# A change to a kernel

A Trainium2 kernel in Tile for eight cores. Each change is traced through the code before it is run; then its result is given, and at the end why.

## The inputs

From the reference program:

~~~python
kernel_name = 'mk_rec_standalone_d1_rec_r8_585824'
_drawn_inputs = setup_float32
def setup_float32(seed: int=0):
    np.random.seed(seed)
    _w = jnp.asarray
    def _rec_inputs():
        import jax
        import jax.numpy as jnp
        _rk = jax.random.key(0)
        r_x = -0.000154596 + 0.999967 * jax.random.normal(jax.random.fold_in(_rk, 1), (2048, 64, 128), jnp.float32)
        return r_x
    r_x = _rec_inputs()
    def _L0_rec_setup():
        import jax, jax.numpy as jnp
        import numpy as np
        B, F, E = (2048, 64, 128)
        ATT_D, HEADS = (32, 4)
        def _split_heads(t):
            b, f, _ = t.shape
            return t.reshape(b, f, HEADS, ATT_D).transpose(2, 0, 1, 3)
        key = jax.random.key(0)
        k0, k1, k2, k3, k4 = jax.random.split(key, 5)
        return {'x': jax.random.normal(k0, (B, F, E), dtype=jnp.float32), 'W_query': jax.random.normal(k1, (E, ATT_D * HEADS), dtype=jnp.float32) * 0.05, 'W_key': jax.random.normal(k2, (E, ATT_D * HEADS), dtype=jnp.float32) * 0.05, 'W_value': jax.random.normal(k3, (E, ATT_D * HEADS), dtype=jnp.float32) * 0.05, 'W_res': jax.random.normal(k4, (E, ATT_D * HEADS), dtype=jnp.float32) * 0.05}
    _L0_rec_all = _L0_rec_setup()
    _L0_rec_in = {k: v for k, v in _L0_rec_all.items() if k in ('W_query', 'W_key', 'W_value', 'W_res')}
    del _L0_rec_all
    return {'r_x': r_x, 'L0_rec_W_query': _L0_rec_in['W_query'], 'L0_rec_W_key': _L0_rec_in['W_key'], 'L0_rec_W_value': _L0_rec_in['W_value'], 'L0_rec_W_res': _L0_rec_in['W_res']}
def setup_float32(seed=0):
    import zlib
    import numpy as np
    out = dict(_drawn_inputs(seed))
    spreads = {}
    factors = {}
    for name, (base, spread) in spreads.items():
        noise = np.random.default_rng([zlib.crc32(name.encode()), seed]).standard_normal(out[name].shape)
        drawn = base * np.exp(spread * noise) if base else spread * noise
        out[name] = jnp.asarray(drawn.astype(out[name].dtype))
    for name, factor in factors.items():
        out[name] = (out[name] * factor).astype(out[name].dtype)
    return out
def setup_inputs():
    return {k: jnp.asarray(v).astype(jnp.bfloat16) for k, v in setup_float32(0).items()}
~~~

## The kernel

This version passes the check below.

~~~python
from concourse import bass, mybir
from concourse.libnrt import ArmIdentity
from concourse.kernels.custom_comms.operand import get_peer_info
from concourse.masks import make_identity
BF = mybir.dt.bfloat16
F32 = mybir.dt.float32
ACT = mybir.ActivationFunctionType
ALU = mybir.AluOpType
ENG = mybir.EngineType
NG = 16
NU = 2 * NG
CH = [[u] for u in range(NU)]
NC = len(CH)
CHUNK_OF = {u: c for c, us in enumerate(CH) for u in us}
S = 16
XPRE = 4
LAG = 5
NCR = (NC - S) // 2
_pa = {}
def peer(a, b):
    if not _pa:
        for k in range(128):
            arm = ArmIdentity(k, n=128)
            _pa[arm.logical] = arm.pa
    return get_peer_info(_pa[a], _pa[b])
def input_shard_spec():
    return {}
def kernel(tc, ins, outs):
    nc = tc.nc
    x, out = ins["r_x"], outs[0]
    ws = [ins["L0_rec_W_" + n] for n in ("query", "key", "value", "res")]
    xf = x.rearrange("(r g b) f e -> r g (b f) e", r=8, g=NG)
    of = out.rearrange("(r g b) f e -> r g (b f) e", r=8, g=NG)
    def dst(r, ci):
        us = CH[ci]
        m0 = 2 * (us[0] % 2)
        return of[r, us[0] // 2].rearrange("(m p two) e -> p m (two e)", m=4, two=2)[:, m0 : m0 + 2 * len(us)]
    with (
        tc.sbuf_pool(name="recv", bufs=1) as rp,
        tc.sbuf_pool(name="const", bufs=1) as cp,
        tc.sbuf_pool(name="xin", bufs=16) as xp,
        tc.sbuf_pool(name="work", bufs=2) as wp,
        tc.psum_pool(name="mm", bufs=1) as mmp,
        tc.psum_pool(name="sp", bufs=1) as spp,
        tc.psum_pool(name="op", bufs=1) as opp,
    ):
        recv = rp.tile([128, 7, S, 512], BF, name="recv")
        w = cp.tile([128, 4, 128], BF, name="w")
        xs = [xp.tile([128, 8, 128], BF, name="xs") for _ in range(NG)]
        def load(rank, g, sl=slice(0, 4), after=None):
            d = nc.sync.dma_start(xs[g][:].rearrange("p (m t) e -> p m (t e)", t=2)[:, sl],
                              xf[rank, g].rearrange("(m p two) e -> p m (two e)", m=4, two=2)[:, sl])
            if after is not None:
                tc.add_manual_dep(d.ins, after.ins.name, mybir.DependencyInfo(mybir.DependencyClass.Sync, mybir.DependencyReason.DATA),
                                  reason="pace the loads")
        for arm in tc.SwitchCoreId([ENG.SP], n=128):
            rank = arm.logical % 8
            load(rank, 0, slice(0, 2))
            for i in range(4):
                nc.sync.dma_start(w[:, i, :], ws[i][:, :])
            load(rank, 0, slice(2, 4))
            load(rank, 1)
            load(rank, 2)
        for arm in tc.SwitchCoreId([ENG.SP], n=128):
            rank = arm.logical % 8
            for g in range(3, NG if rank == 0 else XPRE):
                load(rank, g)
        ident = cp.tile([128, 128], BF, name="ident")
        make_identity(nc, ident[:])
        mask = cp.tile([128, 2], F32, name="mask")
        nc.vector.memset(mask[:], 0.0)
        for h in range(4):
            nc.vector.memset(mask[32 * h : 32 * h + 32, h % 2 : h % 2 + 1], 1.0)
        vbds = []
        for i in range(3):
            vb = cp.tile([128, 2, 16, 33], BF, name=f"vbd{i}")
            nc.gpsimd.memset(vb[:], 0.0)
            nc.gpsimd.memset(vb[0:64, 0, :, 32:33], 1.0)
            nc.gpsimd.memset(vb[64:128, 1, :, 32:33], 1.0)
            vbds.append(vb)
        r_all = cp.tile([128, NU, 2, 8], F32, name="r_all")
        okf = cp.tile([128, 8], F32, name="okf")
        nc.vector.memset(okf[:], 1.0)
        okv = cp.tile([128, 1], F32, name="okv")
        ones = cp.tile([128, 1], BF, name="ones")
        nc.vector.memset(ones[:], 1.0)
        xts, qs, ks, vs, es, os_, rps, sps, vps, ops, t1s, xps, pace, q0s = ({} for _ in range(14))
        def T(i):
            xtp = mmp.tile([128, 4, 128], BF, name="xtp", tag="ta")
            for s in range(4):
                nc.tensor.transpose(xtp[:, s, :], xs[i // 2][:, 4 * (i % 2) + s, :], ident[:])
            xps[i] = xtp
        def TE(i):
            xt = wp.tile([128, 2, 128, 2], BF, name="xt", bufs=6)
            xtp = xps[i]
            nc.scalar.copy(xt[:].rearrange("p m c t -> p m t c"), xtp[:].rearrange("p (m t) c -> p m t c", t=2))
            xts[i] = xt
        def Q(i):
            ps = mmp.tile([128, 512], F32, name="psq", tag="tb")
            nc.tensor.matmul(ps[:], w[:, 0, :], xts[i][:].rearrange("p m c t -> p (m c t)"), start=True, stop=True)
            q0 = wp.tile([128, 512], BF, name="q0")
            nc.scalar.copy(q0[:], ps[:])
            q0s[i] = q0
        def QM(i, h2):
            if h2 == 0:
                qs[i] = wp.tile([128, 2, 2, 4, 64], BF, name="q")
            nc.vector.tensor_scalar(qs[i][:, h2].rearrange("p m c q -> p (m c q)"), q0s[i][:], mask[:, h2 : h2 + 1], None,
                                    op0=ALU.mult)
        def QM0(i):
            QM(i, 0)
        def QM1(i):
            QM(i, 1)
        def K(i):
            ps = mmp.tile([128, 512], F32, name="psk", tag="tc_")
            nc.tensor.matmul(ps[:], w[:, 1, :], xts[i][:].rearrange("p m c t -> p (m c t)"), start=True, stop=True)
            k = wp.tile([128, 2, 4, 64], BF, name="k")
            nc.scalar.copy(k[:].rearrange("p m c q -> p (m c q)"), ps[:])
            ks[i] = k
        def V(i):
            ps = mmp.tile([128, 512], F32, name="psv", tag="ta")
            for c in range(4):
                for b in range(2):
                    nc.tensor.matmul(ps[64 * b : 64 * b + 64, c * 128 : (c + 1) * 128],
                                     xts[i][:, b, c * 32 : (c + 1) * 32, :].rearrange("p j t -> p (j t)"),
                                     w[:, 2, :], start=True, stop=True)
            vps[i] = ps
        def VE(i):
            v = wp.tile([128, 16, 32], BF, name="v")
            ps = vps[i]
            nc.vector.tensor_copy(v[:].rearrange("p a d -> p (a d)"), ps[:])
            vb = vbds[i % 3]
            nc.gpsimd.tensor_copy(vb[0:64, 0, :, 0:32], v[0:64])
            nc.gpsimd.tensor_copy(vb[64:128, 1, :, 0:32], v[64:128])
        def SC(i):
            sp = spp.tile([128, 2, 512], F32, name="sp")
            q, k = qs[i], ks[i]
            for c in range(4):
                for b in range(2):
                    for hp in range(2):
                        rows = slice(64 * hp, 64 * hp + 64)
                        nc.tensor.matmul(
                            sp[64 * b : 64 * b + 64, hp, c * 128 : c * 128 + 128],
                            k[rows, b, c, :],
                            q[rows, :, b, c, :].rearrange("p h (j t) -> p h t j", t=2),
                            start=True, stop=True)
            e = wp.tile([128, 2, 4, 2, 2, 32], BF, name="e")
            nc.scalar.activation(e[:].rearrange("p a c h t j -> p (a c h t j)"),
                                 sp[:].rearrange("p h c -> p (h c)"), ACT.Exp)
            es[i] = e
        def R(i):
            ps = mmp.tile([128, 2, 2, 128], F32, name="psr", tag="td")
            for b in range(2):
                for t in range(2):
                    nc.tensor.matmul(ps[:, t, b, :], xts[i][:, b, :, t], w[:, 3, :], start=True, stop=True)
            rps[i] = ps
        def AV(i):
            op = opp.tile([128, 2, 512], F32, name="op")
            opv = op[:, :, 0:264].rearrange("p t (b h d) -> p t b h d", b=2, h=4)
            e, vb = es[i], vbds[i % 3]
            for t in range(2):
                for h in range(4):
                    for c in range(4):
                        nc.tensor.matmul(
                            opv[32 * c : 32 * c + 32, t, :, h, :],
                            e[:, h // 2, c, h % 2, t, :],
                            vb[:, :, c * 4 + h, :],
                            start=True, stop=True, tile_position=(0, 32 * c))
            ops[i] = op[:, :, 0:264].rearrange("p t (a d) -> p t a d", d=33)
        def F0(i):
            nc.vector.reciprocal(r_all[:, i], ops[i][:, :, :, 32])
        def F1(i):
            t1 = wp.tile([128, 2, 8, 32], F32, name="t1")
            nc.vector.tensor_tensor(t1[:], ops[i][:, :, :, 0:32], r_all[:, i].unsqueeze(3).broadcast_to([128, 2, 8, 32]), op=ALU.mult)
            t1s[i] = t1
        def F2(i):
            ci = CHUNK_OF[i]
            os_[ci] = wp.tile([128, 2, 2, 128], BF, name="o1", bufs=6)
            nc.vector.tensor_tensor(
                os_[ci][:].rearrange("p b t c -> p t b c"),
                t1s[i][:].rearrange("p t (b h) d -> p t b (h d)", b=2),
                rps[i][:], op=ALU.add)
        def F3(i):
            of_ = os_[CHUNK_OF[i]][:].rearrange("p m t c -> p (m t c)")
            pace[CHUNK_OF[i]] = nc.vector.tensor_scalar(of_, of_, 0.0, None, op0=ALU.max)
        def exact_unit(xst, u, dst_ap):
            xtp = mmp.tile([128, 4, 128], BF, name="xtp", tag="ta")
            for s in range(4):
                nc.tensor.transpose(xtp[:, s, :], xst[:, 4 * u + s, :], ident[:])
            xt = wp.tile([128, 2, 128, 2], BF, name="xt", bufs=6)
            nc.vector.tensor_copy(xt[:].rearrange("p m c t -> p m t c"), xtp[:].rearrange("p (m t) c -> p m t c", t=2))
            xts["x"] = xt
            Q("x")
            QM0("x")
            QM1("x")
            K("x")
            q, k, vb = qs["x"], ks["x"], vbds[u]
            ps = mmp.tile([128, 512], F32, name="psv", tag="ta")
            for c in range(4):
                for b in range(2):
                    nc.tensor.matmul(ps[64 * b : 64 * b + 64, c * 128 : (c + 1) * 128],
                                     xt[:, b, c * 32 : (c + 1) * 32, :].rearrange("p j t -> p (j t)"),
                                     w[:, 2, :], start=True, stop=True)
            v = wp.tile([128, 16, 32], BF, name="v")
            nc.vector.tensor_copy(v[:].rearrange("p a d -> p (a d)"), ps[:])
            nc.gpsimd.tensor_copy(vb[0:64, 0, :, 0:32], v[0:64])
            nc.gpsimd.tensor_copy(vb[64:128, 1, :, 0:32], v[64:128])
            sq = spp.tile([128, 2, 512], F32, name="sp")
            for c in range(4):
                for b in range(2):
                    for h2 in range(2):
                        for hp in range(2):
                            rows = slice(64 * hp, 64 * hp + 64)
                            c0 = c * 128 + h2 * 64
                            nc.tensor.matmul(sq[64 * b : 64 * b + 64, hp, c0 : c0 + 64], q[rows, h2, b, c, :], k[rows, b, c, :],
                                             start=True, stop=True)
            mx = wp.tile([128, 16], F32, name="mx", bufs=1)
            sqv = sq[:].rearrange("p a (n k) -> p (a n) k", k=64)
            nc.vector.tensor_reduce(mx[:], sqv, axis=mybir.AxisListType.X, op=ALU.max)
            sh = wp.tile([128, 16, 64], F32, name="sh", bufs=1)
            nc.vector.tensor_tensor(sh[:], sqv, mx[:].unsqueeze(2).broadcast_to([128, 16, 64]), op=ALU.subtract)
            pr = wp.tile([128, 16, 64], BF, name="pr", bufs=1)
            nc.scalar.activation(pr[:], sh[:], ACT.Exp)
            pt = spp.tile([128, 2, 512], F32, name="sp")
            for n in range(16):
                for b in range(2):
                    nc.tensor.matmul(pt[64 * b : 64 * b + 64, n // 8, (n % 8) * 64 : (n % 8) * 64 + 64], pr[:, n, :],
                                     ident[:, 64 * b : 64 * b + 64], start=True, stop=True)
            e = wp.tile([128, 2, 4, 2, 32, 2], BF, name="e")
            nc.scalar.copy(e[:].rearrange("p a c h j t -> p (a c h j t)"), pt[:].rearrange("p h c -> p (h c)"))
            R("x")
            op = opp.tile([128, 2, 512], F32, name="op")
            opv = op[:, :, 0:264].rearrange("p t (b h d) -> p t b h d", b=2, h=4)
            for t in range(2):
                for h in range(4):
                    for c in range(4):
                        nc.tensor.matmul(opv[32 * c : 32 * c + 32, t, :, h, :], e[:, h // 2, c, h % 2, :, t],
                                         vb[:, :, c * 4 + h, :], start=True, stop=True, tile_position=(0, 32 * c))
            op8 = op[:, :, 0:264].rearrange("p t (a d) -> p t a d", d=33)
            rz = wp.tile([128, 2, 8], F32, name="rz", bufs=1)
            nc.vector.reciprocal(rz[:], op8[:, :, :, 32])
            t1 = wp.tile([128, 2, 8, 32], F32, name="t1")
            nc.vector.tensor_tensor(t1[:], op8[:, :, :, 0:32], rz[:].unsqueeze(3).broadcast_to([128, 2, 8, 32]), op=ALU.mult)
            o = wp.tile([128, 2, 2, 128], BF, name="o1", bufs=6)
            nc.vector.tensor_tensor(o[:].rearrange("p b t c -> p t b c"),
                                    t1[:].rearrange("p t (b h) d -> p t b (h d)", b=2), rps["x"][:], op=ALU.add)
            of_ = o[:].rearrange("p m t c -> p (m t c)")
            nc.vector.tensor_scalar(of_, of_, 0.0, None, op0=ALU.max)
            nc.sync.dma_start(dst_ap[:, 2 * u : 2 * u + 2], o[:].rearrange("p m t c -> p m (t c)"))
        def credit(cc, credits, base, k):
            for r in range(1, 8):
                p = peer(base, base + r)
                cc.remote_sem_update(credits[k], pid=p.peer_pid, routing_id=p.peer_routing_id,
                                     dma_engine_mask=p.peer_dma_mask & -p.peer_dma_mask,
                                     release=[recv[:, r - 1, 2 * k % S : 2 * k % S + 2, :]])
        def send(cc, credits, ci):
            o = os_[ci]
            n = 512 * len(CH[ci])
            for arm in tc.SwitchCoreId([ENG.Pool, ENG.SP], n=128):
                rank = arm.logical % 8
                base = arm.logical - rank
                if rank == 0:
                    nc.sync.dma_start(dst(0, ci), o[:].rearrange("p m t c -> p m (t c)"))
                    tot = sum(bin(peer(base + r, base).peer_dma_mask).count("1") for r in range(1, 8))
                    cc.wait_inc(cc.sems[ci], tot, acquire=[recv[:, :, ci % S, 0:n]])
                    m0 = 2 * (ci % 2)
                    for m in range(2):
                        nc.sync.dma_start(
                            of[1:8, ci // 2].rearrange("r (m p two) e -> m p r (two e)", m=4, two=2)[m0 + m],
                            recv[:, :, ci % S, 256 * m : 256 * m + 256])
                    k = (ci - LAG) // 2
                    if ci % 2 == 1 and 0 <= k < NCR:
                        credit(cc, credits, base, k)
                else:
                    if ci >= S and ci % 2 == 0:
                        cc.wait_inc(credits[(ci - S) // 2], 1, block_collective=True)
                    if ci % 2 == 0 and ci // 2 + XPRE < NG:
                        load(rank, ci // 2 + XPRE, after=pace[ci])
                    p = peer(arm.logical, base)
                    cc.remote_dma(recv[:, rank - 1, ci % S, 0:n], o[:].rearrange("p m t c -> p (m t c)"),
                                  remote_sem=cc.sems[ci], pid=p.peer_pid, routing_id=p.peer_routing_id,
                                  dma_engine_mask=p.peer_dma_mask)
        with tc.collective(replica_groups=[list(range(8))], shared_outs=[recv[:], okf[:]], sems=NC + NCR + 1) as cc:
            credits = cc.sems[NC : NC + NCR]
            oksem = cc.sems[NC + NCR]
            with tc.manual_schedule(engines={ENG.PE, ENG.Activation, ENG.DVE, ENG.Pool}):
                done = {}
                def run(f, i):
                    if 0 <= i < NU and (f, i) not in done:
                        done[f, i] = 1
                        f(i)
                def fin(i):
                    run(F3, i)
                    ci = CHUNK_OF.get(i)
                    if ci is not None and CH[ci][-1] == i and ("s", i) not in done:
                        done["s", i] = 1
                        send(cc, credits, ci)
                for i in range(-3, NU + 2):
                    run(AV, i - 1)
                    run(F0, i - 1)
                    run(SC, i)
                    run(V, i + 1)
                    run(VE, i + 1)
                    run(F1, i - 1)
                    run(R, i - 1)
                    run(Q, i + 2)
                    run(K, i + 2)
                    run(QM0, i + 1)
                    run(T, i + 3)
                    run(TE, i + 3)
                    run(F2, i - 1)
                    run(QM1, i + 1)
                    fin(i - 1)
                rf = r_all[:].rearrange("p u t a -> p (u t a)")
                lo = wp.tile([128, NU * 16], F32, name="lo", bufs=1)
                nc.vector.tensor_scalar(lo[:], rf, 1e-24, None, op0=ALU.is_gt)
                nc.vector.scalar_tensor_tensor(lo[:], rf, 1e24, lo[:], op0=ALU.is_lt, op1=ALU.mult)
                nc.vector.tensor_reduce(okv[:], lo[:], axis=mybir.AxisListType.X, op=ALU.min)
            for arm in tc.SwitchCoreId([ENG.Pool, ENG.SP], n=128):
                rank = arm.logical % 8
                base = arm.logical - rank
                if rank == 0:
                    tot = sum(bin(peer(base + r, base).peer_dma_mask).count("1") for r in range(1, 8))
                    cc.wait_inc(oksem, tot, acquire=[okf[:]])
                else:
                    p = peer(arm.logical, base)
                    cc.remote_dma(okf[:, rank : rank + 1], okv[:], remote_sem=oksem, pid=p.peer_pid,
                                  routing_id=p.peer_routing_id, dma_engine_mask=p.peer_dma_mask)
        okb = cp.tile([128, 1], BF, name="okb")
        okm = cp.tile([128, 1], F32, name="okm")
        nc.vector.tensor_reduce(okm[:], okf[:], axis=mybir.AxisListType.X, op=ALU.min)
        nc.vector.tensor_tensor(okb[:], okm[:], okv[:], op=ALU.mult)
        okp = mmp.tile([1, 1], F32, name="okp", tag="tb")
        nc.tensor.matmul(okp[:], okb[:], ones[:], start=True, stop=True)
        oki = cp.tile([1, 1], mybir.dt.int32, name="oki")
        nc.vector.tensor_copy(oki[:], okp[:])
        okr = nc.values_load(oki[0:1, 0:1], min_val=0, max_val=128)
        with tc.If(okr < 128):
            xg = x.rearrange("(g b) f e -> g (b f) e", b=16)
            og = out.rearrange("(g b) f e -> g (b f) e", b=16)
            with tc.For_i(0, 8 * NG, 1) as gi:
                xst = xp.tile([128, 8, 128], BF, name="xs")
                nc.sync.dma_start(xst[:].rearrange("p (m t) e -> p m (t e)", t=2),
                                  xg[bass.ds(gi, 1)].rearrange("o (m p two) e -> p (o m) (two e)", m=4, two=2))
                for u in range(2):
                    exact_unit(xst, u, og[bass.ds(gi, 1)].rearrange("o (m p two) e -> p (o m) (two e)", m=4, two=2))
~~~

## The check

Each version is built for the chip and then run in the instruction-level simulator with its race detector on. The run must end, and the outputs must be finite and agree with the reference within bounds. A version can fail by a data race, a semaphore race, a deadlock, NaN or inf, wrong values, a read of memory that it has not written, or a refusal by the build. The simulator fills memory that was never written with NaN and refuses most reads of bytes that still belong to an earlier tile. Tile gives a tile its slot at its first write; tiles of one tag take their slots in the order in which the code first writes them, while other ready work may be reordered; a deadlock over slots is found when the kernel is built.

## Change 1, to the kernel above

~~~diff
--- before.py
+++ after.py
@@ -23,6 +23,45 @@
             arm = ArmIdentity(k, n=128)
             _pa[arm.logical] = arm.pa
     return get_peer_info(_pa[a], _pa[b])
+ORDER = """
+W.4 T.0.0 W.2 TE.0.A Q.0.1 K.0.2 QB.0.A QA.0.D T.1.3 KE.0.A V.0.0 TE.1.D T.2.1 VE.0.A S.0 TE.2.D Q.1.2 VB.0
+EX.0 T.3.3 QB.1.D Q.2.0 R.0.1 QA.1.A QE.2.D AV.0 TE.3.A K.1.2 F0.0 QM0.2 V.1.0 KE.1.A F1.0 Q.3.3 VE.1.A QM1.2
+S.1 F2.0 QE.3.A T.4.2 VB.1 R.1.0 EX.1 K.2.3 F3.0 QM0.3 V.2.1 QM1.3 KE.2.A VE.2.D AV.1 TE.4.A S.2 F0.1 VB.2
+F1.1 T.5.3 EX.2 Q.4.1 R.2.2 F2.1 QE.4.A AV.2 F3.1 TE.5.A K.3.0 F0.2 V.3.1 QM0.4 KE.3.A F1.2 Q.5.3 VE.3.A S.3
+QM1.4 QE.5.A F2.2 T.6.0 VB.3 R.3.1 EX.3 K.4.3 F3.2 V.4.2 QM0.5 QM1.5 KE.4.A VE.4.D AV.3 TE.6.A S.4 F0.3 VB.4
+F1.3 T.7.3 EX.4 Q.6.2 R.4.0 F2.3 QE.6.A AV.4 F3.3 TE.7.A K.5.1 F0.4 V.5.2 QM0.6 KE.5.A F1.4 Q.7.3 VE.5.A S.5
+QM1.6 QE.7.A F2.4 T.8.1 VB.5 R.5.2 EX.5 K.6.3 F3.4 V.6.0 QM0.7 QM1.7 KE.6.A VE.6.D AV.5 TE.8.A S.6 F0.5 VB.6
+F1.5 T.9.3 EX.6 Q.8.0 R.6.1 F2.5 QE.8.A AV.6 F3.5 TE.9.A K.7.2 F0.6 V.7.0 QM0.8 KE.7.A F1.6 Q.9.3 VE.7.A S.7
+QM1.8 QE.9.A F2.6 T.10.2 VB.7 R.7.0 EX.7 K.8.3 F3.6 V.8.1 QM0.9 QM1.9 KE.8.A VE.8.D AV.7 TE.10.A S.8 F0.7 VB.8
+F1.7 T.11.3 EX.8 Q.10.1 R.8.2 F2.7 QE.10.A AV.8 F3.7 TE.11.A K.9.0 F0.8 V.9.1 QM0.10 KE.9.A F1.8 Q.11.3 VE.9.A
+S.9 QM1.10 QE.11.A F2.8 T.12.0 VB.9 R.9.1 EX.9 K.10.3 F3.8 V.10.2 QM0.11 QM1.11 KE.10.A VE.10.D AV.9 TE.12.A
+S.10 F0.9 VB.10 F1.9 T.13.3 EX.10 Q.12.2 R.10.0 F2.9 QE.12.A AV.10 F3.9 TE.13.A K.11.1 F0.10 V.11.2 QM0.12
+KE.11.A F1.10 Q.13.3 VE.11.A S.11 QM1.12 QE.13.A F2.10 T.14.1 VB.11 R.11.2 EX.11 K.12.3 F3.10 V.12.0 QM0.13
+QM1.13 KE.12.A VE.12.D AV.11 TE.14.A S.12 F0.11 VB.12 F1.11 T.15.3 EX.12 Q.14.0 R.12.1 F2.11 QE.14.A AV.12
+F3.11 TE.15.A K.13.2 F0.12 V.13.0 QM0.14 KE.13.A F1.12 Q.15.3 VE.13.A S.13 QM1.14 QE.15.A F2.12 T.16.2 VB.13
+R.13.0 EX.13 K.14.3 F3.12 V.14.1 QM0.15 QM1.15 KE.14.A VE.14.D AV.13 TE.16.A S.14 F0.13 VB.14 F1.13 T.17.3
+EX.14 Q.16.1 R.14.2 F2.13 QE.16.A AV.14 F3.13 TE.17.A K.15.0 F0.14 V.15.1 QM0.16 KE.15.A F1.14 Q.17.3 VE.15.A
+S.15 QM1.16 QE.17.A F2.14 T.18.0 VB.15 R.15.1 EX.15 K.16.3 F3.14 V.16.2 QM0.17 QM1.17 KE.16.A VE.16.D AV.15
+TE.18.A S.16 F0.15 VB.16 F1.15 T.19.3 EX.16 Q.18.2 R.16.0 F2.15 QE.18.A AV.16 F3.15 TE.19.A K.17.1 F0.16
+V.17.2 QM0.18 KE.17.A F1.16 Q.19.3 VE.17.A S.17 QM1.18 QE.19.A F2.16 T.20.1 VB.17 R.17.2 EX.17 K.18.3 F3.16
+V.18.0 QM0.19 QM1.19 KE.18.A VE.18.D AV.17 TE.20.A S.18 F0.17 VB.18 F1.17 T.21.3 EX.18 Q.20.0 R.18.1 F2.17
+QE.20.A AV.18 F3.17 TE.21.A K.19.2 F0.18 V.19.0 QM0.20 KE.19.A F1.18 Q.21.3 VE.19.A S.19 QM1.20 QE.21.A F2.18
+T.22.2 VB.19 R.19.0 EX.19 K.20.3 F3.18 V.20.1 QM0.21 QM1.21 KE.20.A VE.20.D AV.19 TE.22.A S.20 F0.19 VB.20
+F1.19 T.23.3 EX.20 Q.22.1 R.20.2 F2.19 QE.22.A AV.20 F3.19 TE.23.A K.21.0 F0.20 V.21.1 QM0.22 KE.21.A F1.20
+Q.23.3 VE.21.A S.21 QM1.22 QE.23.A F2.20 T.24.0 VB.21 R.21.1 EX.21 K.22.3 F3.20 V.22.2 QM0.23 QM1.23 KE.22.A
+VE.22.D AV.21 TE.24.A S.22 F0.21 VB.22 F1.21 T.25.3 EX.22 Q.24.2 R.22.0 F2.21 QE.24.A AV.22 F3.21 TE.25.A
+K.23.1 F0.22 V.23.2 QM0.24 KE.23.A F1.22 Q.25.3 VE.23.A S.23 QM1.24 QE.25.A F2.22 T.26.1 VB.23 R.23.2 EX.23
+K.24.3 F3.22 V.24.0 QM0.25 QM1.25 KE.24.A VE.24.D AV.23 TE.26.A S.24 F0.23 VB.24 F1.23 T.27.3 EX.24 Q.26.0
+R.24.1 F2.23 QE.26.A AV.24 F3.23 TE.27.A K.25.2 F0.24 V.25.0 QM0.26 KE.25.A F1.24 Q.27.3 VE.25.A S.25 QM1.26
+QE.27.A F2.24 T.28.2 VB.25 R.25.0 EX.25 K.26.3 F3.24 V.26.1 QM0.27 QM1.27 KE.26.A VE.26.D AV.25 TE.28.A S.26
+F0.25 VB.26 F1.25 T.29.3 EX.26 Q.28.1 R.26.2 F2.25 QE.28.A AV.26 F3.25 TE.29.A K.27.0 F0.26 V.27.1 QM0.28
+KE.27.A F1.26 Q.29.3 VE.27.A S.27 QM1.28 QE.29.A F2.26 T.30.0 VB.27 R.27.1 EX.27 K.28.3 F3.26 V.28.2 QM0.29
+QM1.29 KE.28.A VE.28.D AV.27 TE.30.A S.28 F0.27 VB.28 F1.27 T.31.3 EX.28 Q.30.2 R.28.0 F2.27 QE.30.A AV.28
+F3.27 TE.31.A K.29.1 F0.28 V.29.2 QM0.30 KE.29.A F1.28 Q.31.3 VE.29.A S.29 QM1.30 QE.31.A F2.28 R.29.1 VB.29
+K.30.2 EX.29 V.30.3 F3.28 QM0.31 R.30.0 VE.30.D KE.30.A AV.29 QM1.31 VB.30 S.30 F0.29 F1.29 K.31.3 EX.30
+V.31.2 F2.29 KE.31.A AV.30 F3.29 VE.31.A R.31.1 F0.30 S.31 F1.30 VB.31 EX.31 F2.30 F3.30 AV.31 F0.31 F1.31
+F2.31 F3.31
+""".split()
 def input_shard_spec():
     return {}
 def kernel(tc, ins, outs):
@@ -65,6 +104,8 @@
             rank = arm.logical % 8
             for g in range(3, NG if rank == 0 else XPRE):
                 load(rank, g)
+        zero = cp.tile([128, 512], BF, name="zero")
+        nc.vector.memset(zero[:], 0.0)
         ident = cp.tile([128, 128], BF, name="ident")
         make_identity(nc, ident[:])
         mask = cp.tile([128, 2], F32, name="mask")
@@ -84,75 +125,79 @@
         okv = cp.tile([128, 1], F32, name="okv")
         ones = cp.tile([128, 1], BF, name="ones")
         nc.vector.memset(ones[:], 1.0)
-        xts, qs, ks, vs, es, os_, rps, sps, vps, ops, t1s, xps, pace, q0s = ({} for _ in range(14))
-        def T(i):
-            xtp = mmp.tile([128, 4, 128], BF, name="xtp", tag="ta")
+        xts, qs, ks, vs, es, os_, rps, sps, vps, ops, t1s, xps, pace, q0s, qps, kps = ({} for _ in range(16))
+        def T(i, slot=0):
+            xps[i] = mmp.tile([128, 4, 128], BF, name="xtp", tag=f"m{slot}")
             for s in range(4):
-                nc.tensor.transpose(xtp[:, s, :], xs[i // 2][:, 4 * (i % 2) + s, :], ident[:])
-            xps[i] = xtp
-        def TE(i):
-            xt = wp.tile([128, 2, 128, 2], BF, name="xt", bufs=6)
-            xtp = xps[i]
-            nc.scalar.copy(xt[:].rearrange("p m c t -> p m t c"), xtp[:].rearrange("p (m t) c -> p m t c", t=2))
-            xts[i] = xt
-        def Q(i):
-            ps = mmp.tile([128, 512], F32, name="psq", tag="tb")
-            nc.tensor.matmul(ps[:], w[:, 0, :], xts[i][:].rearrange("p m c t -> p (m c t)"), start=True, stop=True)
-            q0 = wp.tile([128, 512], BF, name="q0")
-            nc.scalar.copy(q0[:], ps[:])
-            q0s[i] = q0
-        def QM(i, h2):
-            if h2 == 0:
-                qs[i] = wp.tile([128, 2, 2, 4, 64], BF, name="q")
-            nc.vector.tensor_scalar(qs[i][:, h2].rearrange("p m c q -> p (m c q)"), q0s[i][:], mask[:, h2 : h2 + 1], None,
-                                    op0=ALU.mult)
+                nc.tensor.transpose(xps[i][:, s, :], xs[i // 2][:, 4 * (i % 2) + s, :], ident[:])
+        def copy(eng, dst, src):
+            (nc.vector.tensor_copy if eng == "D" else nc.scalar.copy)(dst, src)
+        def TE(i, eng="A"):
+            xts[i] = wp.tile([128, 2, 128, 2], BF, name="xt", bufs=8)
+            copy(eng, xts[i][:].rearrange("p m c t -> p m t c"), xps[i][:].rearrange("p (m t) c -> p m t c", t=2))
+        def Q(i, slot=1):
+            qps[i] = mmp.tile([128, 512], F32, name="psq", tag=f"m{slot}")
+            nc.tensor.matmul(qps[i][:], w[:, 0, :], xts[i][:].rearrange("p m c t -> p (m c t)"), start=True, stop=True)
+        def QE(i, eng="A"):
+            q0s[i] = wp.tile([128, 512], BF, name="q0", bufs=3)
+            copy(eng, q0s[i][:], qps[i][:])
+        def masked(i, h2, eng, src):
+            if i not in qs or qs[i] is None:
+                qs[i] = wp.tile([128, 2, 2, 4, 64], BF, name="q", bufs=4)
+            q = qs[i][:, h2].rearrange("p m c q -> p (m c q)")
+            if eng == "A":
+                nc.scalar.activation(q, src, ACT.Copy, scale=mask[:, h2 : h2 + 1])
+            else:
+                nc.vector.tensor_scalar(q, src, mask[:, h2 : h2 + 1], None, op0=ALU.mult)
+        def QA(i, eng):
+            masked(i, 0, eng, qps[i][:])
+        def QB(i, eng):
+            masked(i, 1, eng, qps[i][:])
         def QM0(i):
-            QM(i, 0)
+            masked(i, 0, "D", q0s[i][:])
         def QM1(i):
-            QM(i, 1)
-        def K(i):
-            ps = mmp.tile([128, 512], F32, name="psk", tag="tc_")
-            nc.tensor.matmul(ps[:], w[:, 1, :], xts[i][:].rearrange("p m c t -> p (m c t)"), start=True, stop=True)
-            k = wp.tile([128, 2, 4, 64], BF, name="k")
-            nc.scalar.copy(k[:].rearrange("p m c q -> p (m c q)"), ps[:])
-            ks[i] = k
-        def V(i):
-            ps = mmp.tile([128, 512], F32, name="psv", tag="ta")
+            masked(i, 1, "D", q0s[i][:])
+        def K(i, slot=2):
+            kps[i] = mmp.tile([128, 512], F32, name="psk", tag=f"m{slot}")
+            nc.tensor.matmul(kps[i][:], w[:, 1, :], xts[i][:].rearrange("p m c t -> p (m c t)"), start=True, stop=True)
+        def KE(i, eng="A"):
+            ks[i] = wp.tile([128, 2, 4, 64], BF, name="k", bufs=4)
+            copy(eng, ks[i][:].rearrange("p m c q -> p (m c q)"), kps[i][:])
+        def V(i, slot=0):
+            vps[i] = mmp.tile([128, 512], F32, name="psv", tag=f"m{slot}")
             for c in range(4):
                 for b in range(2):
-                    nc.tensor.matmul(ps[64 * b : 64 * b + 64, c * 128 : (c + 1) * 128],
+                    nc.tensor.matmul(vps[i][64 * b : 64 * b + 64, c * 128 : (c + 1) * 128],
                                      xts[i][:, b, c * 32 : (c + 1) * 32, :].rearrange("p j t -> p (j t)"),
                                      w[:, 2, :], start=True, stop=True)
-            vps[i] = ps
-        def VE(i):
-            v = wp.tile([128, 16, 32], BF, name="v")
-            ps = vps[i]
-            nc.vector.tensor_copy(v[:].rearrange("p a d -> p (a d)"), ps[:])
-            vb = vbds[i % 3]
-            nc.gpsimd.tensor_copy(vb[0:64, 0, :, 0:32], v[0:64])
-            nc.gpsimd.tensor_copy(vb[64:128, 1, :, 0:32], v[64:128])
-        def SC(i):
-            sp = spp.tile([128, 2, 512], F32, name="sp")
+        def VE(i, eng="D"):
+            vs[i] = wp.tile([128, 16, 32], BF, name="v", bufs=3)
+            copy(eng, vs[i][:].rearrange("p a d -> p (a d)"), vps[i][:])
+        def VB(i, j=None):
+            vb = vbds[i % 3 if j is None else j]
+            nc.gpsimd.tensor_copy(vb[0:64, 0, :, 0:32], vs[i][0:64])
+            nc.gpsimd.tensor_copy(vb[64:128, 1, :, 0:32], vs[i][64:128])
+        def S_(i):
+            sps[i] = spp.tile([128, 2, 512], F32, name="sp")
             q, k = qs[i], ks[i]
             for c in range(4):
                 for b in range(2):
                     for hp in range(2):
                         rows = slice(64 * hp, 64 * hp + 64)
                         nc.tensor.matmul(
-                            sp[64 * b : 64 * b + 64, hp, c * 128 : c * 128 + 128],
+                            sps[i][64 * b : 64 * b + 64, hp, c * 128 : c * 128 + 128],
                             k[rows, b, c, :],
                             q[rows, :, b, c, :].rearrange("p h (j t) -> p h t j", t=2),
                             start=True, stop=True)
-            e = wp.tile([128, 2, 4, 2, 2, 32], BF, name="e")
-            nc.scalar.activation(e[:].rearrange("p a c h t j -> p (a c h t j)"),
-                                 sp[:].rearrange("p h c -> p (h c)"), ACT.Exp)
-            es[i] = e
-        def R(i):
-            ps = mmp.tile([128, 2, 2, 128], F32, name="psr", tag="td")
+        def EX(i):
+            es[i] = wp.tile([128, 2, 4, 2, 2, 32], BF, name="e", bufs=3)
+            nc.scalar.activation(es[i][:].rearrange("p a c h t j -> p (a c h t j)"),
+                                 sps[i][:].rearrange("p h c -> p (h c)"), ACT.Exp)
+        def R(i, slot=3):
+            rps[i] = mmp.tile([128, 2, 2, 128], F32, name="psr", tag=f"m{slot}")
             for b in range(2):
                 for t in range(2):
-                    nc.tensor.matmul(ps[:, t, b, :], xts[i][:, b, :, t], w[:, 3, :], start=True, stop=True)
-            rps[i] = ps
+                    nc.tensor.matmul(rps[i][:, t, b, :], xts[i][:, b, :, t], w[:, 3, :], start=True, stop=True)
         def AV(i):
             op = opp.tile([128, 2, 512], F32, name="op")
             opv = op[:, :, 0:264].rearrange("p t (b h d) -> p t b h d", b=2, h=4)
@@ -173,34 +218,40 @@
             nc.vector.tensor_tensor(t1[:], ops[i][:, :, :, 0:32], r_all[:, i].unsqueeze(3).broadcast_to([128, 2, 8, 32]), op=ALU.mult)
             t1s[i] = t1
         def F2(i):
-            ci = CHUNK_OF[i]
-            os_[ci] = wp.tile([128, 2, 2, 128], BF, name="o1", bufs=6)
+            os_[i] = wp.tile([128, 2, 2, 128], BF, name="o1", bufs=6)
             nc.vector.tensor_tensor(
-                os_[ci][:].rearrange("p b t c -> p t b c"),
+                os_[i][:].rearrange("p b t c -> p t b c"),
                 t1s[i][:].rearrange("p t (b h) d -> p t b (h d)", b=2),
                 rps[i][:], op=ALU.add)
         def F3(i):
-            of_ = os_[CHUNK_OF[i]][:].rearrange("p m t c -> p (m t c)")
-            pace[CHUNK_OF[i]] = nc.vector.tensor_scalar(of_, of_, 0.0, None, op0=ALU.max)
+            of_ = os_[i][:].rearrange("p m t c -> p (m t c)")
+            pace[i] = nc.vector.tensor_scalar(of_, of_, 0.0, None, op0=ALU.max)
+        def W(n):
+            warm = opp.tile([128, 2, 512], F32, name="op")
+            for _ in range(n):
+                nc.tensor.matmul(warm[:, 0, :], zero[:, 0:128], zero[:], start=True, stop=True)
         def exact_unit(xst, u, dst_ap):
-            xtp = mmp.tile([128, 4, 128], BF, name="xtp", tag="ta")
+            xtp = mmp.tile([128, 4, 128], BF, name="xtp", tag="td" if i in (1, 2) else "ta")
             for s in range(4):
                 nc.tensor.transpose(xtp[:, s, :], xst[:, 4 * u + s, :], ident[:])
-            xt = wp.tile([128, 2, 128, 2], BF, name="xt", bufs=6)
+            xt = wp.tile([128, 2, 128, 2], BF, name="xt", bufs=8)
             nc.vector.tensor_copy(xt[:].rearrange("p m c t -> p m t c"), xtp[:].rearrange("p (m t) c -> p m t c", t=2))
             xts["x"] = xt
+            qs["x"] = None
             Q("x")
+            QE("x")
             QM0("x")
             QM1("x")
             K("x")
+            KE("x")
             q, k, vb = qs["x"], ks["x"], vbds[u]
-            ps = mmp.tile([128, 512], F32, name="psv", tag="ta")
+            ps = mmp.tile([128, 512], F32, name="psv", tag="m0")
             for c in range(4):
                 for b in range(2):
                     nc.tensor.matmul(ps[64 * b : 64 * b + 64, c * 128 : (c + 1) * 128],
                                      xt[:, b, c * 32 : (c + 1) * 32, :].rearrange("p j t -> p (j t)"),
                                      w[:, 2, :], start=True, stop=True)
-            v = wp.tile([128, 16, 32], BF, name="v")
+            v = wp.tile([128, 16, 32], BF, name="v", bufs=3)
             nc.vector.tensor_copy(v[:].rearrange("p a d -> p (a d)"), ps[:])
             nc.gpsimd.tensor_copy(vb[0:64, 0, :, 0:32], v[0:64])
             nc.gpsimd.tensor_copy(vb[64:128, 1, :, 0:32], v[64:128])
@@ -225,7 +276,7 @@
                 for b in range(2):
                     nc.tensor.matmul(pt[64 * b : 64 * b + 64, n // 8, (n % 8) * 64 : (n % 8) * 64 + 64], pr[:, n, :],
                                      ident[:, 64 * b : 64 * b + 64], start=True, stop=True)
-            e = wp.tile([128, 2, 4, 2, 32, 2], BF, name="e")
+            e = wp.tile([128, 2, 4, 2, 32, 2], BF, name="e", bufs=3)
             nc.scalar.copy(e[:].rearrange("p a c h j t -> p (a c h j t)"), pt[:].rearrange("p h c -> p (h c)"))
             R("x")
             op = opp.tile([128, 2, 512], F32, name="op")
@@ -283,33 +334,13 @@
             credits = cc.sems[NC : NC + NCR]
             oksem = cc.sems[NC + NCR]
             with tc.manual_schedule(engines={ENG.PE, ENG.Activation, ENG.DVE, ENG.Pool}):
-                done = {}
-                def run(f, i):
-                    if 0 <= i < NU and (f, i) not in done:
-                        done[f, i] = 1
-                        f(i)
-                def fin(i):
-                    run(F3, i)
-                    ci = CHUNK_OF.get(i)
-                    if ci is not None and CH[ci][-1] == i and ("s", i) not in done:
-                        done["s", i] = 1
-                        send(cc, credits, ci)
-                for i in range(-3, NU + 2):
-                    run(AV, i - 1)
-                    run(F0, i - 1)
-                    run(SC, i)
-                    run(V, i + 1)
-                    run(VE, i + 1)
-                    run(F1, i - 1)
-                    run(R, i - 1)
-                    run(Q, i + 2)
-                    run(K, i + 2)
-                    run(QM0, i + 1)
-                    run(T, i + 3)
-                    run(TE, i + 3)
-                    run(F2, i - 1)
-                    run(QM1, i + 1)
-                    fin(i - 1)
+                fns = dict(T=T, TE=TE, Q=Q, QE=QE, QA=QA, QB=QB, QM0=QM0, QM1=QM1, K=K, KE=KE, V=V, VE=VE, VB=VB, S=S_, EX=EX,
+                           R=R, AV=AV, F0=F0, F1=F1, F2=F2, F3=F3, W=W)
+                for step in ORDER:
+                    f, i, *arg = step.split(".")
+                    fns[f](int(i), *arg)
+                    if f == "F3":
+                        send(cc, credits, int(i))
                 rf = r_all[:].rearrange("p u t a -> p (u t a)")
                 lo = wp.tile([128, NU * 16], F32, name="lo", bufs=1)
                 nc.vector.tensor_scalar(lo[:], rf, 1e-24, None, op0=ALU.is_gt)
@@ -329,7 +360,7 @@
         okm = cp.tile([128, 1], F32, name="okm")
         nc.vector.tensor_reduce(okm[:], okf[:], axis=mybir.AxisListType.X, op=ALU.min)
         nc.vector.tensor_tensor(okb[:], okm[:], okv[:], op=ALU.mult)
-        okp = mmp.tile([1, 1], F32, name="okp", tag="tb")
+        okp = mmp.tile([1, 1], F32, name="okp", tag="m1")
         nc.tensor.matmul(okp[:], okb[:], ones[:], start=True, stop=True)
         oki = cp.tile([1, 1], mybir.dt.int32, name="oki")
         nc.vector.tensor_copy(oki[:], okp[:])
~~~

### Trace

1. The diff, hunk by hunk.
   - `ORDER`: a string of steps, `name.unit[.slot or engine]`.
   - `zero`: [128, 512] BF in pool `const`, set to 0.0 on VectorE.
   - Stage functions: PSUM tags `ta`, `tb`, `tc_`, `td` of pool `mm` become `m0` to `m3`, chosen by `slot`. Evacuations become separate steps (`TE`, `QE`, `QA`, `QB`, `KE`, `VE`, `EX`), and `VB` takes over the GpSimd copies. More `bufs`: xt 8, q0 3, q 4, k 4, v 3, e 3.
   - `F2`, `F3`: `os_` and `pace` are keyed by unit. `W` is new and writes tag `op`.
   - `exact_unit`: `xtp` takes `tag="td" if i in (1, 2) else "ta"`; `psv` takes `m0`; `QE` and `KE` calls are added, with `qs["x"] = None`; bufs of xt, v and e follow.
   - The driver runs `ORDER` and calls `send` after each `F3`.
   - `okp` moves from `tb` to `m1`.

2. Step parsing. `f, i, *arg = step.split(".")` gives for "T.0.0" `T(0, "0")`, tag `m0`; for "QB.0.A" `QB(0, "A")`; for "S.0" `S_(0)`; for "W.4" four warm matmuls. Default slots are integers, and `f"m{slot}"` gives the same names. `i` stays a string in `kernel`'s scope; after the last step, "F3.31", it is "31".

3. Is `W` legal? `zero[:, 0:128]` and `zero[:]` are BF in SBUF, written by the memset. The output `warm[:, 0, :]` is 512 fp32, one bank, with `start=True`. Nothing reads `warm`; AV.0 is the next `op` tile and overwrites the columns it later reads. Legal.

4. Slot rotation over the first trips.
   - T.0 m0, read by TE.0; V.0 takes m0 next, after TE.0.
   - Q.0 m1, read by QB.0 and QA.0; T.2 takes m1 after both.
   - K.0 m2, read by KE.0; Q.1 takes m2 later.
   - T.1 m3, read by TE.1; T.3 takes m3 later.
   - R.0 m1, after TE.2; F2.0 reads it before V.2 takes m1.
   - Q.1 m2: QB.1 and QA.1 both precede K.1 on m2.
   - Q.2 m0 after VE.0; QE.2 precedes V.1 on m0.
   Each old tile has had its last reader listed before the new first write. No cycle in the prologue.

5. A middle trip, units 15 and 16. T.16 m2 is read by TE.16. K.14 is m3, read by KE.14 before T.17 m3. Q.16 m1 comes after F2.13 has read R.13... correction: R.13 is m0, V.14 is m1 and VE.14 precedes Q.16 m1. R.14 m2 comes after TE.16, and F2.14 precedes V.16 m2. V.15 m1 comes after QE.16. These close.

6. The tail. R.29 m1, K.30 m2, V.30 m3, R.30 m0: F2.28 has read R.28 (m0) before R.30. K.31 m3 follows VE.30; V.31 m2 follows KE.30; R.31 m1 follows F2.29. Closes. `okp` on m1 is one fp32 element, after F2.31 has read R.31.

7. Are the masked forms right? QB.0 uses `ACT.Copy` with `scale=mask[:, 1:2]`; the Trainium skill's ScalarE page allows a [128,1] per-partition scale and PSUM input. QA.0 writes half 0 of the same q tile, which `masked` allocates once. For units 2 onward `QE` fills `q0` first, and `QM0` and `QM1` read it. Both halves are written before S reads `q`.

8. The vbd buffers. VB.3 reuses vbds[0] after AV.0; it is listed after AV.2, and Tile orders the GpSimd writes behind AV.0's reads. The ones column 32 is untouched. AV.i follows VB.i for every unit looked at, including VB.31 before AV.31. Closes.

9. The sends. `CH` has one unit per chunk, so `os_[i]` and `os_[CHUNK_OF[i]]` are the same key. F3 appears in unit order in the string, so chunk order and the credit formulas are unchanged. `pace[ci]` exists when `send` runs.

10. SBUF per partition, in bytes. recv 114688, xs 16 × 2048 = 32768. Work: xt 8192, q0 3072, q 8192, k 4096, v 3072, e 6144, t1 4096, o1 6144, lo 2048, mx 64, sh 4096, pr 2048, rz 64 = 51328. Const: w 1024, zero 1024, ident 256, vbd 6336, r_all 2048, the small tiles about 224 when padded to 32 bytes = 10912. Sum 209696 against about 208 KiB. It fits by about 3.2 KiB, as far as the printed tiles go.

11. PSUM by banks, main part. `m0` to `m3` are one bank each (xtp is 1024 bytes, padded to one bank; the others are 2048): 4. `sp` is [128, 2, 512] F32, 4096 bytes: 2 banks. `op` is the same: 2 banks. The sum is 8. The Trainium skill's PSUM page gives 8 banks of 2 KiB per partition, so the main part fills PSUM exactly.

12. Does any other PSUM tag remain? `exact_unit` holds `xtp = mmp.tile([128, 4, 128], BF, name="xtp", tag="td" if i in (1, 2) else "ta")`. Is `i` defined there? It is no parameter, so it is `kernel`'s local, "31" at this point. A string is not in `(1, 2)`, so the tag is `ta`; there is no NameError. Either branch would name a tag other than `m0` to `m3`.

13. Is `exact_unit` built at all? `with tc.If(okr < 128)` is a runtime condition, and the body of `For_i` is traced once with `u` 0 and 1. So `ta` is requested, and its first write, the transposes, is scheduled, even though the fallback may never run.

14. Can `ta` borrow a bank? In these PSUM pools, each with `bufs=1`, tiles share slots only under the same tag. `mmp`, `spp` and `opp` are opened in one `with` and stay open through the fallback; each of their tags keeps its own slots. In the fallback itself `m0` (psv), `m1` (Q), `m2` (K), `m3` (R), `sp` and `op` are all used too. The tag `ta` makes a fifth `mm` bank: 5 + 2 + 2 = 9 banks, 18 KiB against 16 KiB. The old kernel had `ta`, `tb`, `tc_`, `td`, four banks, and 8 in all. This suspicion does not close.

15. The rest of `exact_unit`. `qs["x"] = None` makes `masked` allocate a fresh q for each `u`. `QE("x")` precedes `QM0("x")`, and `KE("x")` fills `ks["x"]`. These raise nothing.

16. Weighing. The main schedule closes in slots, readers and sends. The one fault is the left-over tag `ta`, which needs a ninth PSUM bank where there are eight. It does not depend on the schedule or the data and is met while the kernel is built. The forecast is a refusal for lack of PSUM space; a slot deadlock reported by the build is a lesser possibility if the allocator waited for a bank instead.

Verdict before the run: the build refuses it (chance of passing: 4 in 100).

### Result

The version was refused by the build.

~~~text
ValueError: Not enough space for pool "op" with 4 kb per partition, max_allocated=0 in MemoryType.PSUM. There was 1 banks left
Pool allocated at kernel.py:96
~~~

## Trying a fix

Steps 12 to 14 of the trace found this fault. Pool "op" needs 4 kb, which is two banks, and one is left: `m0` to `m3` and `ta` take five, `sp` two. The repair gives `xtp` an existing tag; `m0` restores its old sharing with `psv`.

~~~diff
--- before.py
+++ after.py
@@ -232,5 +232,5 @@
                 nc.tensor.matmul(warm[:, 0, :], zero[:, 0:128], zero[:], start=True, stop=True)
         def exact_unit(xst, u, dst_ap):
-            xtp = mmp.tile([128, 4, 128], BF, name="xtp", tag="td" if i in (1, 2) else "ta")
+            xtp = mmp.tile([128, 4, 128], BF, name="xtp", tag="m0")
             for s in range(4):
                 nc.tensor.transpose(xtp[:, s, :], xst[:, 4 * u + s, :], ident[:])
~~~

Pool `mm` then holds four banks, and with `sp` and `op` the total is eight. In the fallback, `tensor_copy` into `xt` reads `xtp` before `psv` takes `m0`, while Q, K and R use `m1`, `m2` and `m3`, so no slot cycle arises. The remaining risks are the SBUF total, about 3.2 KiB below the limit, and a slip in the long `ORDER` that the refusal hid. A pass is the likely result. Chance of passing: 87 in 100.

The patched version passed the check.

The pass confirms that the tag of `xtp` was the fault, and that the SBUF total and the order of `ORDER` hold for the check, though the patched version was not run on a chip. The patch cures the fault for the check. It adds only the wait of `xtp` and `psv` for each other's bank, which they shared as `ta` before the change, and gives up nothing of the change. The code shows no other place to mend.

## Why change 1 failed

Tiles of one tag share `bufs` slots, and each PSUM slot is padded to a bank, so every further tag of pool `mm` costs a bank of its own, in a fallback behind a runtime condition too. This comes from the code and from the 8 banks of the Trainium skill's PSUM page. Before the change `xtp` in `exact_unit` used a tag that the main path already held.

On a chip. The build refuses this version, so no program exists and nothing reaches a chip.

The trace in hindsight. Steps 12 to 14 decided it. Two other steps are wrong in points that change nothing. Step 1 lists `TE` and `VE` among the evacuations that become separate steps, but both were separate functions before the change. Step 3 calls AV.0 the next `op` tile, but after `W.4` the next one is that of `W.2`, and AV.0 follows it. Step 5 corrected its own slip over R.13 within its text. The slot deadlock that step 16 held as a lesser possibility did not come: the build reported lack of space. The pass of the patched version bears out for the check the slot order of steps 4 to 6 and the SBUF fit of step 10. The trace named no second fault, and the run showed none.

To carry over. When a change renames tags of a PSUM pool, list every remaining `tag=` in that pool, including those in a runtime-conditional fallback and those chosen by a variable captured from an outer scope, and add up the banks of all PSUM pools that are open together again: they must come to no more than 8.
